# A change to a kernel

A Trainium2 kernel in raw Bass. Each change is traced through the code before it is run; then its result is given, and at the end why.

## The inputs

From the reference program:

~~~python
kernel_name = 'mk_seq_preln_d4_jaxref_r8_83fd7d'
~~~

The reference program's inputs, by name, type and shape:

~~~text
L0_attn_x: float32 [1, 2048, 128]
L0_attn_qkv_w: float32 [128, 384]
L0_attn_qkv_b: float32 [384]
L0_attn_rq_w: float32 [128, 32]
L0_attn_rq_b: float32 [32]
L0_attn_rkv_w: float32 [128, 64]
L0_attn_rkv_b: float32 [64]
L0_attn_rout_w: float32 [32, 128]
L0_attn_rout_b: float32 [128]
L0_attn_out_w: float32 [128, 128]
L0_attn_out_b: float32 [128]
L0_attn_gl_w: float32 [8, 1]
L0_attn_gr_w: float32 [8, 1]
L0_ffn_w_gate: float32 [352, 128]
L0_ffn_w_up: float32 [352, 128]
L0_ffn_w_down: float32 [128, 352]
L1_attn_Wq: float32 [128, 128]
L1_attn_Wk: float32 [128, 128]
L1_attn_Wv: float32 [128, 128]
L1_ffn_rw1: float32 [128, 128]
L1_ffn_rb1: float32 [128]
L1_ffn_rw2: float32 [128, 8]
L1_ffn_rb2: float32 [8]
L1_ffn_we1: float32 [8, 128, 512]
L1_ffn_be1: float32 [8, 512]
L1_ffn_we2: float32 [8, 512, 128]
L1_ffn_be2: float32 [8, 128]
L2_attn_Wq: float32 [128, 128]
L2_attn_Wk: float32 [128, 128]
L2_attn_Wv: float32 [128, 128]
L2_attn_Wo: float32 [128, 128]
L2_attn_q_scale: float32 [16]
L2_attn_k_scale: float32 [16]
L2_ffn_wqkv: float32 [2, 128, 1536]
L2_ffn_q_scale: float32 [2, 64]
L2_ffn_k_scale: float32 [2, 64]
L2_ffn_wo: float32 [2, 512, 128]
L2_ffn_ln_g: float32 [2, 128]
L2_ffn_ln_b: float32 [2, 128]
L2_ffn_w1: float32 [2, 128, 682]
L2_ffn_b1: float32 [2, 682]
L2_ffn_w2: float32 [2, 341, 128]
L2_ffn_b2: float32 [2, 128]
L3_attn_in_proj_w: float32 [772, 128]
L3_attn_conv_w: float32 [512, 4]
L3_attn_conv_b: float32 [512]
L3_attn_dt_bias: float32 [4]
L3_attn_A_log: float32 [4]
L3_attn_D: float32 [4]
L3_attn_norm_w: float32 [256]
L3_attn_out_proj_w: float32 [128, 256]
L3_attn_dec_w: float32 [3, 128]
L3_attn_dec_b: float32 [3]
L3_ffn_router_weight: float32 [128, 16]
L3_ffn_gate_up_proj: float32 [16, 128, 128]
L3_ffn_gate_up_proj_bias: float32 [16, 128]
L3_ffn_down_proj: float32 [16, 64, 128]
L3_ffn_down_proj_bias: float32 [16, 128]
~~~

## The kernel

This version passes the check below. Parts that the changes do not touch are left out, as marked.

~~~python
from contextlib import ExitStack
import numpy as np
import concourse.bass as bass
from concourse import mybir
F32 = mybir.dt.float32
BF16 = mybir.dt.bfloat16
ALU = mybir.AluOpType
ACT = mybir.ActivationFunctionType
AX = mybir.AxisListType
P = 128
S = 2048
NT = S // P
CH = 512
NC = S // CH
H = 16
# ... lines 16 to 139 left out
        def _(sp):
            sp.dma_start(out[0].rearrange("(t p) d -> p t d", p=P), g.X[:]).then_inc(stored, 16)
            sp.wait_ge(stored, 16)
    st.close()
def layernorm_transpose(nc, g, name, keep_rows=None, normalise=True, src=None, shifted=False, on_sync=None, on_pool=None):
    st = Stage(nc, name)
    X = g.X if src is None else src
    stats = st.sb("stats", [P, NT, 6])
    mv = st.sb("mv", [P, NT, 2])
    std = st.sb("std", [P, NT])
    rstd = st.sb("rstd", [P, NT])
    xn = keep_rows if keep_rows is not None else (st.sb("xn", [P, NT, P]) if normalise else X)
    psT = [st.ps(f"psT{i}") for i in range(2)]
    stats_ready, moments_ready, std_ready, rstd_ready = (
        st.sem("stats_ready"), st.sem("moments_ready"), st.sem("std_ready"), st.sem("rstd_ready"))
    xn_ready, transposed, copied = st.sem("xn_ready"), st.sem("transposed"), st.sem("copied")
    upper_copied = st.sem("upper_copied")
    with st.block() as block:
        def shift_upper(dve):
            nc.vector.memset(g.XnT[P // 2:P, 0:1], 0.0).then_inc(upper_copied, 1)
            for c in range(NC):
                n = CH if c < NC - 1 else CH - 1
                dve.wait_ge(transposed, 4 * (c + 1))
                nc.vector.tensor_copy(g.XnT[P // 2:P, c * CH + 1:c * CH + 1 + n],
                                      psT[c % 2][P // 2:P, 0:n]).then_inc(upper_copied, 1)
        if on_sync is not None:
            @block.sync
            def _(sp):
                on_sync(sp)
        if on_pool is not None:
            @block.gpsimd
            def _(pool):
                on_pool(pool)
        def rows(dve):
            for t in range(NT):
                nc.vector.bn_stats(stats[:, t, :], X[:, t, :]).then_inc(stats_ready, 1)
            for t in range(NT):
                dve.wait_ge(stats_ready, t + 1)
                nc.vector.bn_aggr(mv[:, t, :], stats[:, t, :]).then_inc(moments_ready, 1)
            dve.wait_ge(std_ready, 1)
            nc.vector.reciprocal(rstd[:], std[:]).then_inc(rstd_ready, 1)
            dve.wait_ge(rstd_ready, 1)
            for t in range(NT):
                nc.vector.tensor_scalar(xn[:, t, :], X[:, t, :], mv[:, t, 0:1], rstd[:, t:t + 1],
                                        ALU.subtract, ALU.mult).then_inc(xn_ready, 1)
        @block.vector
        def _(dve):
            if normalise:
                rows(dve)
            if shifted:
                shift_upper(dve)
        @block.scalar
        def _(act):
            if normalise:
                act.wait_ge(moments_ready, NT)
                nc.scalar.activation(std[:], mv[:, :, 1], ACT.Sqrt, bias=1e-5).then_inc(std_ready, 1)
            top = P // 2 if shifted else P
            for c in range(NC):
                act.wait_ge(transposed, 4 * (c + 1))
                nc.scalar.activation(g.XnT[0:top, c * CH:(c + 1) * CH], psT[c % 2][0:top, :], ACT.Copy).then_inc(copied, 1)
        @block.tensor
        def _(pe):
            for t in range(NT):
                if normalise:
                    pe.wait_ge(xn_ready, t + 1)
                if t % 4 == 0 and t >= 8:
                    pe.wait_ge(copied, t // 4 - 1)
                    if shifted:
                        pe.wait_ge(upper_copied, t // 4)
                nc.tensor.transpose(psT[t // 4 % 2][:, t % 4 * P:(t % 4 + 1) * P], xn[:, t, :],
                                    g.ident[:]).then_inc(transposed, 1)
    st.close()
def query_block(kind, at):
    return at % 4 * 4 + at // 4 if kind == "causal" else at
def store_head(sp, g, h, oh, stored):
    for c in range(NC):
        sp.dma_start(g.CT[h * HD:(h + 1) * HD, c * CH:(c + 1) * CH], oh[32 * c:32 * c + HD, :]).then_inc(stored, 16)
    sp.dma_start(g.den[h * HD:(h + 1) * HD, :], oh[HD::32, :].rearrange("c (s j) -> c s j", j=SEG)).then_inc(stored, 16)
def load_maxima(sp, qh, mT, loaded):
    sp.dma_start(qh[QK_ROWS:QK_ROWS + 3, :].rearrange("i (t j) -> i t j", j=P),
# ... lines 220 to 226 stand in the diff
    prob = [st.sb(f"prob{i}", [P, CH]) for i in range(NB)]
    oh = [st.sb(f"oh{i}", [P, CH]) for i in range(2)]
    mrow, mrest = st.sb("mrow", [P, NT]), st.sb("mrest", [P, NT])
    negm = [st.sb(f"negm{i}", [P, NT]) for i in range(2)]
    mb = st.sb("mb", [P, P // NT, NT], BF16)
    mT = [st.sb(f"mT{i}", [3 * NT, P], BF16) for i in range(2)]
    psA = [st.ps(f"psA{i}", 2 * CH) for i in range(2)]
    psB = [st.ps(f"psB{i}") for i in range(3)]
    psV = st.ps("psV")
    ones_copied, v_zeroed, v_ones_set, mb_zeroed = [st.sem(n) for n in ("ones_copied", "v_zeroed", "v_ones_set", "mb_zeroed")]
    qk_loaded = [st.sem(f"qk_loaded{i}") for i in range(BUFS)]
    vh_ready, a_scored, a_freed, negm_ready = [st.sem(n) for n in ("vh_ready", "a_scored", "a_freed", "negm_ready")]
    split_step, m_loaded = st.sem("split_step"), [st.sem(f"m_loaded{i}") for i in range(2)]
    b_scored, b_exped, zeroed, pv_done, o_copied = [
        st.sem(n) for n in ("b_scored", "b_exped", "zeroed", "pv_done", "o_copied")]
    o_stored = [st.sem(f"o_stored{i}") for i in range(2)]
    slots = [("scores", 0, n) for n in range(LEAD)]
    group_end = []
    for h in range(H):
        slots += [("scores", h, n) for n in range(LEAD, NA)]
        if h + 1 < H:
            slots += [("scores", h + 1, n) for n in range(GAP)]
        slots.append(("maxima", h, 0))
        if h + 1 < H:
            slots += [("scores", h + 1, n) for n in range(GAP, LEAD)]
        group_end.append(len(slots))
    turned_by = {h: i + 1 for i, (what, h, n) in enumerate(slots) if what == "maxima"}
    per_head = group_end[1] - group_end[0]
    def key_blocks(u):
        return u // 2 + 8 * (u % 2), u // 2 + 8 * (u % 2) + 4
    def columns(u):
        return CH - P if key_blocks(u)[1] == NT - 1 else CH
    with st.block() as block:
        @block.sync
        def _(sp):
            def copy_ones(b):
                sp.dma_start(kh[b][QK_ROWS:QK_ROWS + 3, :], first.kh[QK_ROWS:QK_ROWS + 3, :]).then_inc(ones_copied, 16)
            def load_qk(h):
                b = h % BUFS
                if h >= BUFS:
                    sp.wait_ge(b_scored, NB * (h - BUFS + 1))
                for i in range(3):
                    sp.dma_start(qh[b][3 * HD * i:3 * HD * (i + 1), :], g.qparts[i:i + 1, h * HD:(h + 1) * HD, :]
                                 .broadcast_to([3, HD, S])).then_inc(qk_loaded[b], 16)
                sp.dma_start(kh[b][0:QK_ROWS, :], g.kparts[h:h + 1].broadcast_to([3, 3 * HD, S])).then_inc(qk_loaded[b], 16)
            def load_m(h):
                sp.wait_ge(a_freed, turned_by[h])
                load_maxima(sp, qh[h % BUFS], mT[h % 2], m_loaded[h % 2])
            def store_o(h):
                b = h % 2
                sp.wait_ge(o_copied, h + 1)
                store_head(sp, g, h, oh[b], o_stored[b])
            load_qk(1)
            for b in range(1, BUFS):
                copy_ones(b)
            load_m(0)
            load_qk(2)
            for h in range(H):
                if h + 3 < H:
                    load_qk(h + 3)
                if h + 1 < H:
                    load_m(h + 1)
                if h:
                    store_o(h - 1)
            store_o(H - 1)
            for b in range(2):
                sp.wait_ge(o_stored[b], 80 * H // 2)
        @block.gpsimd
        def _(pool):
            tt, copy = nc.gpsimd.tensor_tensor, nc.gpsimd.tensor_copy
            steps = [0]
            def lay_v(h):
                if h >= 2:
                    pool.wait_ge(pv_done, 4 * (h - 1))
                copy(vh[h % 2][:, :, 0:HD], g.V[:, :, h * HD:(h + 1) * HD]).then_inc(vh_ready, 1)
            def chain(ins):
                ins.then_inc(split_step, 1)
                steps[0] += 1
                pool.wait_ge(split_step, steps[0])
            def split_maxima(h):
                pool.wait_ge(negm_ready, h + 1)
                if h:
                    pool.wait_ge(a_scored, turned_by[h - 1])
                m = negm[h % 2]
                chain(copy(mb[:, 0, :], m[:]))
                chain(tt(mrest[:], m[:], mb[:, 0, :], ALU.subtract))
                chain(copy(mb[:, 1, :], mrest[:]))
                chain(tt(mb[:, 2, :], mrest[:], mb[:, 1, :], ALU.subtract))
            def zero_outside(h, u):
                pool.wait_ge(b_exped, NB * h + u + 1)
                p = prob[u][:].rearrange("p (k e n) -> p k e n", e=2, n=P)
                behind = columns(u) // P - 2
                own, after = p[:, :, 0, :], p[:, 0:behind, 1, :]
                nc.gpsimd.affine_select(out=own, in_=own, compare_op=ALU.is_ge, fill=0.0, base=-1,
                                        pattern=[[0, 2], [1, P]], channel_multiplier=-1).then_inc(zeroed, 1)
                nc.gpsimd.affine_select(out=after, in_=after, compare_op=ALU.is_ge, fill=0.0, base=-1,
                                        pattern=[[0, behind], [-P, P]], channel_multiplier=P + 1).then_inc(zeroed, 1)
            nc.gpsimd.memset(mb[:], 0.0).then_inc(mb_zeroed, 1)
            for p in range(2):
                nc.gpsimd.memset(vh[p][:], 0.0).then_inc(v_zeroed, 1)
            pool.wait_ge(v_zeroed, 2)
            for p in range(2):
                nc.gpsimd.memset(vh[p][:, :, HD:HD + 1], 1.0).then_inc(v_ones_set, 1)
            pool.wait_ge(v_ones_set, 2)
            pool.wait_ge(mb_zeroed, 1)
            lay_v(0)
            lay_v(1)
            split_maxima(0)
            for h in range(H):
                for u in range(NB):
                    zero_outside(h, u)
                    if u == 1 and h + 1 < H:
                        split_maxima(h + 1)
                    if u == 4 and 2 <= h + 1 < H:
                        lay_v(h + 1)
        @block.tensor
        def _(pe):
            mm = nc.tensor.matmul
            def fill_slot(i):
                what, h, n = slots[i]
                ps, b = psA[i % 2], h % BUFS
                if i >= 2:
                    pe.wait_ge(a_freed, i - 1)
                if what == "maxima":
                    pe.wait_ge(split_step, 4 * (h + 1))
                    nc.tensor.transpose(ps[:].bitcast(BF16)[:, 0:P], mb[:].rearrange("p a b -> p (a b)"),
                                        g.identb[:]).then_inc(a_scored, 1)
                    return
                if n == 0:
                    if h:
                        pe.wait_ge(qk_loaded[b], 64 * (h // BUFS + (b > 0)))
                for e in range(2):
                    mm(ps[:, e * CH:(e + 1) * CH], g.identb[:], (g.window_q if n + e else g.window_q0)[:], start=True,
                       stop=False, skip_group_check=True)
                for i in range(4):
                    qb = 4 * n + i
                    oldest = max(qb - 1, 0)
                    ins = mm(ps[:, (2 * i + 2) * P - (qb + 1 - oldest) * P:(2 * i + 2) * P], qh[b][0:QK_ROWS, qb * P:(qb + 1) * P],
                             kh[b][0:QK_ROWS, oldest * P:(qb + 1) * P], start=False, stop=True, skip_group_check=True)
                ins.then_inc(a_scored, 1)
            def score(h, u):
                n, b = NB * h + u, h % BUFS
                if u == 0:
                    if h:
                        pe.wait_ge(ones_copied, 16 * (BUFS - 1))
                    pe.wait_ge(m_loaded[h % 2], 16 * (h // 2 + 1))
                if n >= 3:
                    pe.wait_ge(b_exped, n - 2)
                for i, kb in enumerate(key_blocks(u)):
                    cols = min(2, NT - kb) * P
                    ins = mm(psB[n % 3][:, 2 * i * P:2 * i * P + cols], kh[b][0:QKM_ROWS, kb * P:(kb + 1) * P],
                             qh[b][0:QKM_ROWS, kb * P:kb * P + cols], start=True, stop=True, skip_group_check=True)
                ins.then_inc(b_scored, 1)
            def values(h, j):
                pe.wait_ge(b_exped, NB * h + 2 * j + 2)
                pe.wait_ge(zeroed, 2 * NB * h + 4 * j + 4)
                if j == 0:
                    pe.wait_ge(vh_ready, h + 1)
                    if h:
                        pe.wait_ge(o_copied, h)
                for e in range(1 if j < 3 else 2):
                    for c in range(NC - e):
                        kb, to = 4 * c + j, c + e
                        lo, at, n = 2 * P * (c % 2) + e * P, (0 if e else j) * P, (2 if j < 3 else 1) * P
                        ins = mm(psV[32 * to:32 * to + 32, at:at + n], vh[h % 2][:, kb, :], prob[2 * j + c // 2][:, lo:lo + n],
                                 start=j == 0, stop=j == 3, skip_group_check=True)
                ins.then_inc(pv_done, 1)
            pe.wait_ge(mb_zeroed, 1)
            done, wave = 0, 0
            while done < group_end[0]:
                fill_slot(done)
                done += 1
            for h in range(H):
                begin, end = done, group_end[min(h + 1, H - 1)]
                for u in range(NB):
                    score(h, u)
                    while wave < 4 * H and 2 * wave + 1 + LATE <= NB * h + u:
                        values(wave // 4, wave % 4)
                        wave += 1
                    while done < min(end, begin + (per_head * (u + 1) + NB - 1) // NB):
                        fill_slot(done)
                        done += 1
            while wave < 4 * H:
                values(wave // 4, wave % 4)
                wave += 1
        @block.scalar
        def _(act):
            def copy_o(h):
                b = h % 2
                act.wait_ge(pv_done, 4 * (h + 1))
                if h >= 2:
                    act.wait_ge(o_stored[b], 80 * (h // 2))
                nc.scalar.activation(oh[b][:], psV[:], ACT.Copy).then_inc(o_copied, 1)
            for h in range(H):
                for u in range(NB):
                    n = NB * h + u
# ... lines 423 to 427 left out
                    if u == LATE and h:
# ... lines 429 to 431 left out
        def _(dve):
            for i, (what, h, n) in enumerate(slots):
# ... lines 434 to 443 left out
                if n == NA - 1:
# ... lines 445 to 449 left out
def wide_attention_core(nc, g, name, scale, first):
    st = Stage(nc, name)
    NU, PER_KB, LEAD, GAP = 2 * NT, NC, 8, 4
# ... lines 453 to 474 left out
    slots = [("scores", 0, n) for n in range(LEAD)]
    group_end = []
    for h in range(H):
        slots += [("scores", h, n) for n in range(LEAD, NU)]
        gap = GAP if h else 1
# ... lines 480 to 482 left out
        if h + 1 < H:
            slots += [("scores", h + 1, n) for n in range(gap, LEAD)]
# ... lines 485 to 488 left out
    with st.block() as block:
# ... lines 490 to 539 left out
        def _(pool):
# ... lines 541 to 550 left out
            def split_maxima(h):
                pool.wait_ge(negm_ready, h + 1)
                if h:
                    pool.wait_ge(a_scored, turned_by[h - 1])
                m = negm[h % 2]
                chain(copy(mb[:, 0, :], m[:]))
                chain(tt(mrest[:], m[:], mb[:, 0, :], ALU.subtract))
                chain(copy(mb[:, 1, :], mrest[:]))
                chain(tt(mb[:, 2, :], mrest[:], mb[:, 1, :], ALU.subtract))
# ... lines 560 to 569 left out
            for h in range(H):
                split_maxima(h)
# ... lines 572 to 720 left out
def causal_attention_core(nc, g, name, scale, first):
    st = Stage(nc, name)
    a_units, b_units = causal_maxima_plan(), causal_exponentials_plan()
    NA, NB, RING = len(a_units), len(b_units), 8
    LEAD, GAP = NA // 4, NA // 8
# ... lines 726 to 747 left out
    slots = [("scores", 0, n) for n in range(LEAD)]
    group_end = []
    for h in range(H):
        slots += [("scores", h, n) for n in range(LEAD, NA)]
        gap = GAP if h else 1
# ... lines 753 to 755 left out
        if h + 1 < H:
            slots += [("scores", h + 1, n) for n in range(gap, LEAD)]
# ... lines 758 to 762 left out
    LATE = 3
    per_step = group_end[1] - group_end[0]
    split_at = next(u for u in range(NB) if per_step * (u + 1) // NB >= NA - LEAD)
# ... lines 766 to 771 left out
    zeroed_by = {u: sum(len(x) for v, x in diagonal.items() if v <= u) for u in range(NB)}
    with st.block() as block:
        @block.sync
        def _(sp):
            def copy_ones(b):
                sp.dma_start(kh[b][QK_ROWS:QK_ROWS + 3, :], first.kh[QK_ROWS:QK_ROWS + 3, :]).then_inc(ones_copied, 16)
            def load_b(h):
                b = h % 3
                if h >= 3:
                    sp.wait_ge(b_scored, NB * (h - 2))
# ... lines 782 to 809 left out
        def _(pool):
# ... lines 811 to 820 left out
            def split_maxima(h):
                pool.wait_ge(negm_ready, h + 1)
                if h:
                    pool.wait_ge(a_scored, turned_by[h - 1])
                m = negm[h % 2]
                chain(copy(mb[:, 0, :], m[:]))
                chain(tt(mrest[:], m[:], mb[:, 0, :], ALU.subtract))
                chain(copy(mb[:, 1, :], mrest[:]))
                chain(tt(mb[:, 2, :], mrest[:], mb[:, 1, :], ALU.subtract))
            def zero_future(h, u):
                pool.wait_ge(b_exped, NB * h + u + 1)
                for at in diagonal[u]:
                    p = prob[(NB * h + u) % RING][:, at * P:(at + 1) * P]
# ... lines 834 to 845 left out
            split_maxima(0)
            for h in range(H):
                for u in range(NB):
                    if u in diagonal:
                        zero_future(h, u)
                    if u == NB // 4 and 2 <= h + 1 < H:
                        lay_v(h + 1)
                    if u == split_at and h + 1 < H:
                        split_maxima(h + 1)
        @block.tensor
        def _(pe):
# ... lines 857 to 879 left out
            def score(h, u):
                n = NB * h + u
# ... lines 882 to 893 left out
            def values(h, kb):
                pe.wait_ge(b_exped, NB * h + last_unit[kb] + 1)
# ... lines 896 to 901 left out
                for u, pieces in enumerate(b_units):
                    for at, row, c, low, groups in pieces:
                        for i in range(groups if row == kb else 0):
                            lo = at + i * (4 - low)
                            ins = mm(psV[32 * (c + i):32 * (c + i) + 32, low * P:CH], vh[h % 2][:, kb, :],
                                     prob[(NB * h + u) % RING][:, lo * P:(lo + 4 - low) * P], start=kb == 0,
# ... lines 908 to 914 left out
            for h in range(H):
                begin, end = done, group_end[min(h + 1, H - 1)]
                for u in range(NB):
                    score(h, u)
                    while row < NT * H and NB * (row // NT) + last_unit[row % NT] + LATE <= NB * h + u:
                        values(row // NT, row % NT)
                        row += 1
                    while done < min(end, begin + per_step * (u + 1) // NB):
# ... lines 923 to 928 left out
        def _(act):
# ... lines 930 to 936 left out
            for h in range(H):
                for u in range(NB):
                    n = NB * h + u
                    act.wait_ge(b_scored, n + 1)
                    if n >= RING:
                        old_h, old_u = divmod(n - RING, NB)
# ... lines 943 to 945 left out
                    if u == LATE + 1 and h:
# ... lines 947 to 949 left out
        def _(dve):
            nc.vector.memset(mpart[:], -3.0e38).then_inc(low_set, 1)
            dve.wait_ge(low_set, 1)
            for i, (what, h, n) in enumerate(slots):
# ... lines 954 to 965 left out
                if n == NA - 1:
# ... lines 967 to 3006 left out
~~~

## The check

Each version is built for the chip and then run in the instruction-level simulator with its race detector on. The run must end, and the outputs must be finite and agree with the reference within bounds. A version can fail by a data race, a semaphore race, a deadlock, NaN or inf, wrong values, a read of memory that it has not written, or a refusal by the build. The simulator fills memory that was never written with NaN and refuses most reads of bytes that still belong to an earlier tile.

## Change 1, to the kernel above

~~~diff
--- before.py
+++ after.py
@@ -220,7 +220,7 @@
                  mT[:]).then_inc(loaded, 16)
 def window_attention_core(nc, g, name, scale, first):
     st = Stage(nc, name)
-    NA, LEAD, GAP, NB, LATE, BUFS = 4, 3, 1, 8, 3, 4
+    NA, LEAD, GAP, NB, LATE, BUFS = 4, 4, 1, 8, 3, 4
     qh = [first.qh] + [st.sb(f"qh{i}", [P, S], BF16) for i in range(1, BUFS)]
     kh = [first.kh] + [st.sb(f"kh{i}", [P, S], BF16) for i in range(1, BUFS)]
     vh = [st.sb(f"vh{i}", [P, NT, 32]) for i in range(2)]
~~~

### Trace

1. One hunk, in `window_attention_core`: `LEAD` goes from 3 to 4; `NA=4, GAP=1, NB=8, LATE=3, BUFS=4` stay. `LEAD` shapes `slots`, `group_end`, `turned_by` and `per_head`. Through these it touches the order of PE work on `psA`, and the waits on `a_freed`, `a_scored`, `split_step`, `negm_ready` and `qk_loaded`. No tile shape or semaphore changes.

2. The slot list by hand.
 - Old: (0,0)(0,1)(0,2), then (0,3)(1,0)M0(1,1)(1,2) with `group_end[0]`=8, then (1,3)(2,0)M1(2,1)(2,2), end 13.
 - New: four leading scores, then `range(4, 4)` is empty, (1,0)M0(1,1)(1,2)(1,3) with end 9, then (2,0)M1(2,1)(2,2)(2,3), end 14.
 - The flat order is identical, 80 slots in both. M0 is index 5 and `turned_by[0]`=6 both times; `per_head` is 5 both times. Only the group boundaries move, by one slot.

3. Does the `psA` rotation or any a-side buffer lose its guard? Slot i still uses `psA[i % 2]` behind `pe.wait_ge(a_freed, i - 1)`, with the same i for each item. `mb` is rewritten only after `pool.wait_ge(a_scored, turned_by[h - 1])`, whose values are unchanged. That part is intact.

4. Does a score slot now read `qh`/`kh` too early? In head h at u=0, PE fills (h+2,0), formerly at u=1. It still waits `qk_loaded[b], 64 * (h // BUFS + (b > 0))`. The load for h+2 waits `b_scored` 8(h-1), and on the sync queue it stands behind `load_m(h-1)` and `store_o(h-3)`, both served by PE work in head h-2. No cycle there. Overwriting `qh` for head h+4 waits for all b scores of head h, and PE issues head h's a scores before those.

5. First trips. PE fills slots 0 to 8 up front. M0 (slot 5) waits `split_step` 4. Pool runs `split_maxima(0)` before its loop, needing only `negm_ready` 1, which belongs to slot 3, `n == NA - 1`. The DVE body behind that is partly left out. Slot 8, (1,3), waits `a_freed` 7. The start proceeds.

6. Pacing within a head: `(per_head * (u + 1) + NB - 1) // NB` gives 1, 2, 2, 3, 4, 4, 5, 5 for u=0 to 7. In head 0: slot 9 (2,0) at u=0 and slot 10 (M1) at u=1; M1 was at u=3 before. M1 waits `split_step` 8, from `split_maxima(1)`, which pool calls at `u == 1` after `zero_outside(0, 1)`. That waits `b_exped` 2, so exponentials of units 0 and 1, and `score(0, 1)` precedes the fill at u=1 on PE. `negm_ready` 2 comes from slot 8, already filled. No cycle shows, though the margin has fallen to none: one u earlier would block.

7. Middle trip, h=7: begin 44, end 49. Slot 44 is (9,0) at u=0, slot 45 is M8 at u=1. Pool needs `b_exped` 58; `score(7, 1)` makes `b_scored` 58 before that fill. The `prob` reuse for u=0, 1 concerns values(6, 0), issued in head 6 at u=4; the exact ACT wait is left out. The printed lines hold here.

8. Last groups. `group_end[13]`=74, `group_end[14]`=79, and group 15 has no leftover score (`range(4, 4)`) and no next head, so it is M15 alone: slot 79, `group_end[15]`=80. Head 14 therefore has begin 79, end 80. At u=0 the bound is min(80, 79+1)=80, so PE issues M15 immediately after `score(14, 0)` and any due values. Formerly begin was 78: (15,3) went at u=0 and M15 at u=1.

9. Can M15 pass at u=0? It executes `pe.wait_ge(split_step, 4 * (h + 1))`, that is 64. Splits 0 to 14 give 60. `split_maxima(15)` is called in pool's loop with h=14 at `if u == 1 and h + 1 < H`, after `zero_outside(14, 1)`, which waits `b_exped` 8*14+1+1=114. The 114th exponential needs `score(14, 1)`, which PE issues only in its u=1 trip, after M15. PE has issued 113 scores. So PE waits on pool, pool on ACT, ACT on PE: a closed cycle, independent of timing.

10. Weighing: buffers and semaphore counts stay ordered, and the cycle at head 14 is met on every schedule, before any output is complete. The left-out ACT and DVE lines cannot supply the missing score. The forecast is a deadlock.

Verdict before the run: it deadlocks (chance of passing: 3 in 100).

### Result

The version deadlocked.

~~~text
DeadlockException: Deadlock detected!
simulate(): machine quiescent with 17 timeline(s) still parked — deadlock:
  Core 0: PE waits for PL, PL waits for ACT, ACT waits for PE.
  Core 0: PE is stuck at I-2562 (Matmult, kernel.py:352): l0a_core_split_step (Sem115) is 60 and must be >= 64. PL I-1238 (TensorCopy, kernel.py:311) would add 1, but comes 3 instructions after I-1234, where PL is stuck; 3 more instructions would add to it.
  Core 0: PL is stuck at I-1234 (TensorScalarAffineSelect, kernel.py:320): l0a_core_b_exped (Sem119) is 113 and must be >= 114. ACT I-3049 (Activation, kernel.py:426) would add 1, but comes 1 instruction after I-3048, where ACT is stuck; 14 more instructions w
~~~

## Trying a fix

Step 9 found it: I-2562 is M15 holding at `split_step` 60 of 64, and I-1234 is `zero_outside(14, 1)` holding at `b_exped` 113 of 114. The message is cut after that. The repair must let `split_maxima(15)` run after unit 0 alone, keeping `LEAD` at 4.

~~~diff
--- before.py
+++ after.py
@@ -336,5 +336,5 @@
                 for u in range(NB):
                     zero_outside(h, u)
-                    if u == 1 and h + 1 < H:
+                    if u == 0 and h + 1 < H:
                         split_maxima(h + 1)
                     if u == 4 and 2 <= h + 1 < H:
~~~

Split 15 now needs `b_exped` 113, `negm_ready` 16 from slot 78 and `a_scored` for M14, all issued before M15. Earlier heads follow the same order. The waits guarding `mb` and all counts stay. The new risk is that `zero_outside(h, 1)` now stands behind `negm_ready`, whose DVE body is partly left out; likely that DVE work needs nothing later on PE, so a pass is expected. Chance of passing: 91 in 100.

The patched version passed the check.

The run confirms that moving the split to unit 0 breaks the cycle; the patched version was not run on a chip. It cures the fault and keeps `LEAD` at 4, giving up only `zero_outside(h, 1)` running ahead of the split. "The repair must let `split_maxima(15)` run after unit 0 alone" is too strong: holding M15 on PE until after `score(14, 1)`, as the kernel before the change does, would also break this cycle (not run with `LEAD` at 4). "Likely" in the forecast guessed at left-out DVE lines.

## Why change 1 failed

An engine takes its instructions in order, so a wait closes a cycle when what would meet it depends on a later instruction of the same engine. The Trainium skill's big-picture page gives each engine its own stream, synchronised only through semaphores. Before the change, the leftover score of the last head filled the first unit's place ahead of its transpose. A chip would hang as well (not run).

The trace in hindsight. Steps 8 and 9 decided it: slot 79 falls at u = 0 of head 14, one unit before Pool's split in the failing version. Step 6 had already named the danger: "one u earlier would block".

Steps 5 and 7 left the left-out ACT and DVE lines open. The first result settles that the scores and exponentials of heads 0 to 13 get through, since those heads account for 112 counts of `b_exped`. The patched version's pass settles the remaining heads for that order.

To carry over. When a constant moves work between groups of a paced instruction stream, recompute the boundaries of every group, the last and shorter one included, and check that each wait there is met by work that does not need a later instruction of the same stream.
